# A change to a kernel

A Trainium2 kernel in Tile. Each change is traced through the code before it is run; then its result is given, and at the end why.

## The inputs

From the reference program:

~~~python
kernel_name = 'mk_macaron_d1_jaxref_r4_0ed17a'
~~~

The reference program's inputs, by name, type and shape:

~~~text
L0_attn_x: float32 [4, 1024, 512]
L0_attn_W_in: float32 [2048, 512]
L0_attn_conv_w: float32 [1024, 4]
L0_attn_conv_b: float32 [1024]
L0_attn_Wx: float32 [160, 1024]
L0_attn_dt_ln_w: float32 [128]
L0_attn_b_ln_w: float32 [16]
L0_attn_c_ln_w: float32 [16]
L0_attn_Wdt: float32 [1024, 128]
L0_attn_dt_bias: float32 [1024]
L0_attn_A: float32 [1024, 16]
L0_attn_D: float32 [1024]
L0_attn_Wout: float32 [512, 1024]
L0_ffn_gate_w: float32 [1408, 512]
L0_ffn_up_w: float32 [1408, 512]
L0_ffn_down_w: float32 [512, 1408]
L0_ffn_gate_s: float32 [1408]
L0_ffn_up_s: float32 [1408]
L0_ffn_down_s: float32 [512]
~~~

## The kernel

This version passes the check below.

~~~python
from contextlib import ExitStack
import concourse.bass as bass
import concourse.tile as tile
from concourse import mybir
from concourse.masks import make_identity
from concourse._compat import with_exitstack
F32 = mybir.dt.float32
AF = mybir.ActivationFunctionType
ALU = mybir.AluOpType
PSUM = bass.MemoryType.PSUM
P = 128
B, L, H = 4, 1024, 512
I, N, K, R = 1024, 16, 4, 128
INTER = 1408
EPS = 1e-5
KH = H // P
NI = I // P
NF = INTER // P
T = 256
J = T // P
CPB = L // T
NCS = B * CPB
Q = 32
S = P // Q
NS = N // S
BC = 2 * N
RO = R + BC
HEAD = 10
LEAD = 13
BEGUN = 7
THREE = (1, 3, 5, 8, 10, 12)
RING = 15
@with_exitstack
def macaron_kernel(ctx: ExitStack, tc: tile.TileContext, a: dict, out: bass.AP):
    nc = tc.nc
    const = ctx.enter_context(tc.tile_pool(name="const", bufs=1))
    small = ctx.enter_context(tc.tile_pool(name="small", bufs=4))
    p1 = ctx.enter_context(tc.tile_pool(name="p1", bufs=1))
    p2 = ctx.enter_context(tc.tile_pool(name="p2", bufs=2))
    p3 = ctx.enter_context(tc.tile_pool(name="p3", bufs=3))
    p4 = ctx.enter_context(tc.tile_pool(name="p4", bufs=4))
    p8 = ctx.enter_context(tc.tile_pool(name="p8", bufs=8))
    ring = ctx.enter_context(tc.tile_pool(name="ring", bufs=RING))
    dram = ctx.enter_context(tc.tile_pool(name="scratch", bufs=1, space=bass.MemoryType.DRAM))
    dram4 = ctx.enter_context(tc.tile_pool(name="scratch4", bufs=4, space=bass.MemoryType.DRAM))
    ps_a = ctx.enter_context(tc.tile_pool(name="ps_a", bufs=4, space=PSUM))
    ps_y = ctx.enter_context(tc.tile_pool(name="ps_y", bufs=1, space=PSUM))
    ps_m = ctx.enter_context(tc.tile_pool(name="ps_m", bufs=3, space=PSUM))
    yps = ps_y.tile([P, 2, T], F32, name="yps")
    ident = const.tile([P, P], F32, name="ident")
    make_identity(nc, ident)
    neg_half = const.tile([P, 4], F32, name="neg_half")
    nc.gpsimd.memset(neg_half, -0.5)
    fold = const.tile([P, Q], F32, name="fold")
    nc.vector.tensor_tensor(fold, ident[:, 0:Q], ident[:, Q : 2 * Q], ALU.add)
    for s in range(2, S):
        nc.vector.tensor_tensor(fold, fold, ident[:, s * Q : (s + 1) * Q], ALU.add)
    gate_s = const.tile([P, NF], F32, name="gate_s")
    up_s = const.tile([P, NF], F32, name="up_s")
    conv_w = const.tile([P, NI, K], F32, name="conv_w")
    conv_b = const.tile([P, NI], F32, name="conv_b")
    dt_b = const.tile([P, NI], F32, name="dt_b")
    d_w = const.tile([P, NI], F32, name="d_w")
    a_w = const.tile([P, NI * S, NS], F32, name="a_w")
    ln_w = const.tile([P, RO], F32, name="ln_w")
    ds2 = const.tile([P, H], F32, name="ds2")
    w_x = const.tile([P, NI, RO], F32, name="w_x")
    w_dt = const.tile([P, I], F32, name="w_dt")
    state = const.tile([P, NI * S, NS], F32, name="state")
    g_all = const.tile([P, NI, T], F32, name="g")
    back = const.tile([P, KH, K - 1], F32, name="back")
    def load_small():
        nc.scalar.dma_start(out=gate_s, in_=a["gate_s"])
        nc.scalar.dma_start(out=up_s, in_=a["up_s"])
        for t, n in ((conv_w, "conv_w"), (conv_b, "conv_b"), (dt_b, "dt_bias"), (d_w, "D"), (a_w, "A")):
            nc.scalar.dma_start(out=t, in_=a[n])
        for o, n, m in ((0, "dt_ln_w", R), (R, "b_ln_w", N), (R + N, "c_ln_w", N)):
            nc.scalar.dma_start(out=ln_w[:, o : o + m], in_=a[n].partition_broadcast(P))
        nc.scalar.dma_start(out=ds2, in_=a["down_s"].partition_broadcast(P))
        nc.vector.tensor_scalar(ds2, ds2, 0.5, None, ALU.mult)
    def load(**kw):
        return tc.keep_in_program_order(nc.sync.dma_start(**kw))
    def load_resident():
        load(out=w_x, in_=a["Wx"].rearrange("(k p) o -> p k o", p=P))
        load(out=w_dt, in_=a["Wdt"])
    class Work:
        def __init__(self, cost, vector, emit, blocks=(), until=None, settled=False):
            self.cost, self.vector, self.emit, self.settled = cost, vector, emit, settled
            self.blocks, self.until = blocks, until or self
    queue = []
    given, held = {}, {}
    def fetch():
        while queue and sum(map(len, held.values())) < LEAD:
            w = queue[0]
            got = given.setdefault(id(w), [])
            name, it = w.blocks[len(got)]
            t = ring.tile([P, H], F32, tag="w", name=f"w_{name}")
            load(out=t, in_=a[name][it])
            got.append(t)
            held.setdefault(id(w.until), []).append(t)
            if len(got) == len(w.blocks):
                queue.pop(0)
    stores = []
    def store(out, in_):
        stores.append([0, out, in_])
    def write(age=0):
        while stores and stores[0][0] >= age:
            _, out, in_ = stores.pop(0)
            load(out=out, in_=in_)
    pin = tc.keep_in_program_order
    deferred = []
    def defer(parts, emit):
        deferred.append([parts, emit])
    def passed(entries):
        for e in entries:
            e[0] -= 1
        while deferred and deferred[0][0] <= 0:
            deferred.pop(0)[1]()
    def settle():
        while deferred:
            deferred.pop(0)[1]()
    def do(w):
        if w.settled:
            settle()
        before = list(deferred) if w.cost else []
        if w.blocks:
            got = given.pop(id(w))
            assert len(got) == len(w.blocks)
            w.emit(got)
        else:
            w.emit()
        passed(before)
        held.pop(id(w), None)
        fetch()
        for x in stores:
            x[0] += 1
        write(2)
    NOTHING = Work(0, 0, lambda: None)
    def then(f, *args):
        return Work(0, 0, lambda: f(*args))
    def cols(t):
        return t.rearrange("p (k o) -> p k o", k=KH)
    x1 = [dram.tile([P, H], F32, name=f"x1_{r}") for r in range(B * L // P)]
    x2 = [dram.tile([P, H], F32, name=f"x2_{r}") for r in range(B * L // P)]
    def stats(src, name):
        stt = small.tile([P, nc.vector.BN_STATS_DIM], F32, tag="st", name=f"st{name}")
        mv = small.tile([P, nc.vector.BN_AGGR_DIM], F32, tag="mv", name=f"mv{name}")
        ve = small.tile([P, 1], F32, tag="ve", name=f"ve{name}")
        rs = small.tile([P, 1], F32, tag="rs", name=f"rs{name}")
        nb = small.tile([P, 1], F32, tag="nb", name=f"nb{name}")
        nc.vector.bn_stats(stt, src)
        nc.vector.bn_aggr(mv, stt)
        xn = p3.tile([P, H], F32, tag="xn", name=f"xn{name}")
        def roots():
            pin(nc.gpsimd.tensor_scalar(ve, mv[:, 1:2], EPS, None, ALU.add))
            pin(nc.gpsimd.tensor_tensor(rs, ve, neg_half[:, 0:1], ALU.pow))
            pin(nc.gpsimd.tensor_scalar(nb, mv[:, 0:1], rs, -1.0, ALU.mult, ALU.mult))
        left = [roots, lambda: pin(nc.scalar.activation(xn, src, AF.Identity, bias=nb, scale=rs))]
        def more():
            if left:
                left.pop(0)()
                defer(1, more)
        defer(1, more)
        return xn, left
    def flip(cell, dst, name, more=lambda: None):
        xn, left = cell
        while left:
            left.pop(0)()
        tp = ps_m.tile([P, KH, P], F32, tag="mm", name=f"tp{name}")
        for k in range(KH):
            nc.tensor.transpose(tp[:, k, :], xn[:, k * P : (k + 1) * P], ident)
        def out_of():
            pin(nc.scalar.copy(dst, tp))
            more()
        defer(1, out_of)
    class FFN:
        def __init__(self, name, tiles):
            self.name, self.tiles = name, tiles
            self.n = len(tiles) * P
            self.x = {}
        def load(self):
            if any(stage == 2 for stage, _ in self.tiles):
                settle()
                write()
            for t, (stage, r) in enumerate(self.tiles):
                if t in self.x:
                    continue
                x = self.x[t] = p8.tile([P, H], F32, tag="xf", name=f"xf{self.name}_{t}")
                load(out=x, in_=a["x"][r * P : (r + 1) * P, :] if stage == 1 else x2[r])
        def stats(self, t):
            return stats(self.x[t], f"f{self.name}_{t}")
        def flip(self, xn, t):
            if not hasattr(self, "xT"):
                self.xT = p1.tile([P, KH, 2 * T], F32, tag="fxT", name=f"fxT{self.name}")
            flip(xn, self.xT[:, :, t * P : (t + 1) * P], f"f{self.name}_{t}")
        def product(self, name, it, t):
            o = ps_m.tile([P, 2 * T], F32, tag="mm", name=f"{name}{self.name}_{it}")
            w = cols(t)
            for k in range(KH):
                nc.tensor.matmul(
                    o[:, : self.n], lhsT=w[:, k, :], rhs=self.xT[:, k, : self.n],
                    start=(k == 0), stop=(k == KH - 1),
                )
            return o[:, : self.n]
        def gate(self):
            self.done = 0
            def part(it):
                def emit(w):
                    if it == 0:
                        self.hd = p1.tile([P, NF, 2 * T], F32, tag="hd", name=f"hd{self.name}")
                    gp = self.product("gate_w", it, w[0])
                    nc.scalar.activation(
                        self.hd[:, it, : self.n], gp, AF.Copy, scale=gate_s[:, it : it + 1]
                    )
                    if it % 4 == 3 or it == NF - 1:
                        h = self.hd[:, self.done : it + 1, : self.n]
                        nc.scalar.activation(h, h, AF.Silu)
                        self.done = it + 1
                return Work(KH * self.n, 0, emit, [("gate_w", it)], settled=it == 0)
            return [part(it) for it in range(NF)]
        def up(self):
            def part(it):
                def emit(w):
                    up = self.product("up_w", it, w[0])
                    h = self.hd[:, it, : self.n]
                    nc.vector.scalar_tensor_tensor(h, up, up_s[:, it : it + 1], h, ALU.mult, ALU.mult)
                return Work(KH * self.n, self.n, emit, [("up_w", it)])
            return [part(it) for it in range(NF)]
        def down(self):
            wd = []
            def part(t):
                def emit(w=None):
                    wd.extend(w or [])
                    nm = f"{self.name}_{t}"
                    op = ps_m.tile([P, H], F32, tag="mm", name=f"fo{nm}")
                    for it in range(NF):
                        nc.tensor.matmul(
                            op, lhsT=self.hd[:, it, t * P : (t + 1) * P], rhs=wd[it],
                            start=(it == 0), stop=(it == NF - 1),
                        )
                    x = self.x[t]
                    tmp = p2.tile([P, H], F32, tag="tmp", name=f"tmp{nm}")
                    stage, r = self.tiles[t]
                    def scaled():
                        pin(nc.vector.tensor_tensor(tmp, op, ds2, ALU.mult))
                        defer(1, added)
                    def added():
                        pin(nc.gpsimd.tensor_tensor(x, x, tmp, ALU.add))
                        store(x1[r] if stage == 1 else out[r * P : (r + 1) * P, :], x)
                    defer(1, scaled)
                return Work(NF * H, H, emit, [("down_w", it) for it in range(NF)] if t == 0 else ())
            r = [part(t) for t in range(len(self.tiles))]
            r[0].until, r[0].settled = r[-1], True
            return r
    st = {k: {} for k in range(NCS)}
    def prep_load(k):
        settle()
        write()
        for j in range(J):
            x = st[k]["xi", j] = p4.tile([P, H], F32, tag="xi", name=f"xi{k}_{j}")
            load(out=x, in_=x1[k * J + j])
    def prep_stats(k, j):
        return stats(st[k]["xi", j], f"m{k}_{j}")
    def prep_flip(k, j, xn):
        if j == 0:
            st[k]["xnT"] = p1.tile([P, KH, K - 1 + T], F32, tag="xnT", name=f"mxT{k}")
        xnT = st[k]["xnT"]
        def edges():
            if j == 0 and k % CPB == 0:
                pin(nc.gpsimd.memset(xnT[:, :, 0 : K - 1], 0.0))
            elif j == 0:
                pin(nc.gpsimd.tensor_copy(xnT[:, :, 0 : K - 1], back))
            if j == J - 1:
                pin(nc.gpsimd.tensor_copy(back, xnT[:, :, T : T + K - 1]))
        o = K - 1 + j * P
        flip(xn, xnT[:, :, o : o + P], f"m{k}_{j}", edges)
    def prep_conv(k):
        def part(i):
            def emit(w):
                if i == 0:
                    st[k]["u"] = p2.tile([P, NI, T], F32, tag="u", name=f"u{k}")
                u = st[k]["u"]
                hp = ps_m.tile([P, 512], F32, tag="mm", name=f"hp{k}_{i}")
                w = cols(w[0])
                for kk in range(KH):
                    nc.tensor.matmul(
                        hp[:, : K - 1 + T], lhsT=w[:, kk, :], rhs=st[k]["xnT"][:, kk, :],
                        start=(kk == 0), stop=(kk == KH - 1),
                    )
                nc.scalar.activation(
                    u[:, i, :], hp[:, 0:T], AF.Identity,
                    bias=conv_b[:, i : i + 1], scale=conv_w[:, i, 0:1],
                )
                def taps():
                    for q in range(1, K):
                        pin(nc.vector.scalar_tensor_tensor(
                            u[:, i, :], hp[:, q : q + T], conv_w[:, i, q : q + 1], u[:, i, :],
                            ALU.mult, ALU.add,
                        ))
                    if i == NI - 1:
                        defer(1, lambda: pin(nc.scalar.activation(u, u, AF.Silu)))
                defer(1, taps)
            return Work(KH * T, 4 * T, emit, [("W_in", i)], settled=i == 0)
        return [part(i) for i in range(NI)]
    def prep_params(k):
        d = st[k]
        sn = [None] * J
        parts = ((0, R), (R, N), (R + N, N))
        def product(j):
            def emit():
                if j == 0:
                    d["sp"] = ps_m.tile([P, J, T], F32, tag="mm", name=f"sp{k}")
                sp = d["sp"]
                for i in range(NI):
                    nc.tensor.matmul(
                        sp[:, j, :RO], lhsT=d["u"][:, i, j * P : (j + 1) * P], rhs=w_x[:, i, :],
                        start=(i == 0), stop=(i == NI - 1),
                    )
                if j == J - 1:
                    scaled(sp)
            return Work(NI * RO, H, emit, settled=j == 0)
        def scaled(sp):
            todo = []
            for j in range(J):
                nm = f"{k}_{j}"
                sq = p1.tile([P, RO], F32, tag="sq", name=f"sq{nm}")
                ss = small.tile([P, 3], F32, tag="ss", name=f"ss{nm}")
                rr = small.tile([P, 3], F32, tag="rr", name=f"rr{nm}")
                sn[j] = p2.tile([P, RO], F32, tag="sn", name=f"sn{nm}")
                for q, (o, m) in enumerate(parts):
                    nc.scalar.activation(
                        sq[:, o : o + m], sp[:, j, o : o + m], AF.Square, accum_out=ss[:, q : q + 1]
                    )
                nc.gpsimd.tensor_scalar(ss[:, 0:1], ss[:, 0:1], 1.0 / R, EPS, ALU.mult, ALU.add)
                nc.gpsimd.tensor_scalar(ss[:, 1:3], ss[:, 1:3], 1.0 / N, EPS, ALU.mult, ALU.add)
                nc.gpsimd.tensor_tensor(rr, ss, neg_half[:, 0:3], ALU.pow)
                todo.append((j, rr))
            def weigh():
                for j, rr in todo:
                    for q, (o, m) in enumerate(parts):
                        pin(nc.vector.scalar_tensor_tensor(
                            sn[j][:, o : o + m], sp[:, j, o : o + m], rr[:, q : q + 1],
                            ln_w[:, o : o + m], ALU.mult, ALU.mult,
                        ))
            defer(1, weigh)
        def turn():
            tsT = d["tsT"] = p1.tile([P, T], F32, tag="tsT", name=f"tsT{k}")
            bcT = p1.tile([BC, T], F32, tag="bcT", name=f"bcT{k}")
            t1 = ps_m.tile([P, 2, T], F32, tag="mm", name=f"t1{k}")
            for j in range(J):
                c = slice(j * P, (j + 1) * P)
                nc.tensor.transpose(t1[:, 0, c], sn[j][:, 0:R], ident)
                nc.tensor.transpose(t1[0:BC, 1, c], sn[j][:, R:RO], ident)
            nc.vector.tensor_copy(tsT, t1[:, 0, :])
            nc.vector.tensor_copy(bcT, t1[0:BC, 1, :])
            row = dram4.tile([BC // S, S, T], F32, tag="bcd", name=f"bcd{k}")
            load(out=row.rearrange("g s t -> (g s) t"), in_=bcT)
            bc = d["bc"] = p2.tile([P, BC // S, T], F32, tag="bc", name=f"bc{k}")
            for s in range(S):
                load(
                    out=bc[s * Q : (s + 1) * Q],
                    in_=row[:, s, :].unsqueeze(0).to_broadcast([Q, BC // S, T]),
                )
            d["ready"] = True
        return [product(j) for j in range(J)] + [NOTHING, Work(2 * J * P, H, turn, settled=True)]
    def head(k, i):
        d = st[k]
        nm = f"{k}_{i}"
        dp = ps_m.tile([P, 2, T], F32, tag="mm", name=f"dp{nm}")
        z = p1.tile([P, 2, T], F32, tag="z", name=f"z{nm}")
        e = p1.tile([P, 2, T], F32, tag="e", name=f"e{nm}")
        lg = p1.tile([P, 2, T], F32, tag="lg", name=f"lg{nm}")
        dd = p2.tile([P, 2, 2, T], F32, tag="dd", name=f"dd{nm}")
        de = dd[:, :, 0, :]
        def products():
            for q in range(2):
                nc.tensor.matmul(
                    dp[:, q, :], lhsT=w_dt[:, (i + q) * P : (i + q + 1) * P], rhs=d["tsT"],
                    start=True, stop=True,
                )
        def split():
            for q in range(2):
                b = dt_b[:, i + q : i + q + 1]
                pin(nc.scalar.activation(z[:, q, :], dp[:, q, :], AF.Abs, bias=b))
                pin(nc.scalar.activation(dd[:, q, 0, :], dp[:, q, :], AF.Relu, bias=b))
        def logs():
            pin(nc.scalar.activation(z, z, AF.Exp, scale=-1.0))
            pin(nc.scalar.activation(lg, z, AF.Ln, bias=1.0))
        def correct():
            pin(nc.gpsimd.tensor_tensor(e, e, z, ALU.subtract))
            pin(nc.gpsimd.tensor_tensor(lg, lg, e, ALU.subtract))
        def complete():
            pin(nc.gpsimd.tensor_tensor(de, de, lg, ALU.add))
            pin(nc.gpsimd.tensor_tensor(dd[:, :, 1, :], de, d["u"][:, i : i + 2, :], ALU.mult))
            d["dd", i] = dd[:, 0]
            d["dd", i + 1] = dd[:, 1]
        return [
            products,
            split,
            logs,
            lambda: pin(nc.gpsimd.tensor_scalar(e, z, 1.0, 1.0, ALU.add, ALU.subtract)),
            correct,
            complete,
        ]
    def rows(k, i):
        row = st[k]["row", i] = dram4.tile([S, Q, 2 * T], F32, tag="row", name=f"row{k}_{i}")
        load(out=row.rearrange("j p t -> (j p) t"), in_=st[k]["dd", i].rearrange("p a t -> p (a t)"))
    def spread(k, i):
        rep = st[k]["rep", i] = p2.tile([P, S, 2, T], F32, tag="rep", name=f"rep{k}_{i}")
        for s in range(S):
            load(
                out=rep[s * Q : (s + 1) * Q].rearrange("p j a t -> p j (a t)"),
                in_=st[k]["row", i].rearrange("j p t -> p j t"),
            )
    def gate(k):
        def part(i):
            def emit(w):
                assert k == 0 or ("gated", i) in st[k - 1]
                gp = ps_m.tile([P, 512], F32, tag="mm", name=f"gp{k}_{i}")
                w = cols(w[0])
                for kk in range(KH):
                    nc.tensor.matmul(
                        gp[:, :T], lhsT=w[:, kk, :], rhs=st[k]["xnT"][:, kk, K - 1 :],
                        start=(kk == 0), stop=(kk == KH - 1),
                    )
                nc.scalar.copy(g_all[:, i, :], gp[:, :T])
                if i == NI - 1:
                    nc.scalar.activation(g_all, g_all, AF.Silu)
            return Work(KH * T, 0, emit, [("W_in", NI + i)])
        return [part(i) for i in range(NI)]
    def unit(k, i, g):
        d = st[k]
        rep = d["rep", i]
        first, last = k % CPB == 0, k % CPB == CPB - 1
        nm = f"{k}_{i}_{g}"
        b0 = i * S
        if g == 0:
            d["yp"] = yps[:, i % 2, :]
        yp = d["yp"]
        pr = p3.tile([P, S, T], F32, tag="pr", name=f"pr{nm}")
        for h in range(0, S, 2):
            hs = slice(h, h + 2)
            da = ps_a.tile([P, 2, T], F32, tag="da", name=f"da{nm}_{h}")
            sb = p4.tile([P, 2, T], F32, tag="sb", name=f"sb{nm}_{h}")
            for j in range(2):
                nc.scalar.activation(
                    da[:, j, :], rep[:, h + j, 0, :], AF.Exp, scale=a_w[:, b0 + h + j, g : g + 1]
                )
            nc.gpsimd.tensor_tensor(
                sb, rep[:, hs, 1, :], d["bc"][:, g : g + 1, :].to_broadcast([P, 2, T]), ALU.mult
            )
            for j in range(2):
                nc.vector.tensor_tensor_scan(
                    da[:, j, :], da[:, j, :], sb[:, j, :],
                    0.0 if first else state[:, b0 + h + j, g : g + 1], ALU.mult, ALU.add,
                )
            if not last:
                nc.scalar.copy(state[:, b0 + h : b0 + h + 2, g : g + 1], da[:, :, T - 1 : T])
            if chores:
                chores.pop(0)()
            nc.vector.tensor_tensor(
                pr[:, hs, :], da, d["bc"][:, NS + g : NS + g + 1, :].to_broadcast([P, 2, T]), ALU.mult
            )
        summed.append((k, i, g, yp, pr))
    summed = []
    def add_up():
        k, i, g, yp, pr = summed.pop(0)
        for j in range(S):
            nc.tensor.matmul(
                yp[j * Q : (j + 1) * Q, :], lhsT=fold, rhs=pr[:, j, :],
                start=(g == 0), stop=(g == NS - 1),
            )
        if g == NS - 1:
            u = st[k]["u"][:, i, :]
            nc.vector.scalar_tensor_tensor(u, u, d_w[:, i : i + 1], yp, ALU.mult, ALU.add)
    def gated(k, i):
        u = st[k]["u"][:, i, :]
        pin(nc.gpsimd.tensor_tensor(u, u, g_all[:, i, :], ALU.mult))
        st[k]["gated", i] = True
    def tail_load(k):
        for j in range(J):
            x = st[k]["xo", j] = p4.tile([P, H], F32, tag="xi", name=f"xo{k}_{j}")
            load(out=x, in_=x1[k * J + j])
    def tail(k):
        wo = []
        def part(j):
            def emit(w=None):
                wo.extend(w or [])
                assert all(("gated", i) in st[k] for i in range(NI))
                x = st[k]["xo", j]
                op = ps_m.tile([P, H], F32, tag="mm", name=f"op{k}_{j}")
                for i in range(NI):
                    nc.tensor.matmul(
                        op, lhsT=st[k]["u"][:, i, j * P : (j + 1) * P], rhs=wo[i],
                        start=(i == 0), stop=(i == NI - 1),
                    )
                nc.vector.tensor_tensor(x, x, op, ALU.add)
                if k + 1 < NCS:
                    store(x2[k * J + j], x)
            return Work(NI * H, H, emit, [("Wout", i) for i in range(NI)] if j == 0 else (), settled=j == 0)
        r = [part(j) for j in range(J)]
        r[0].until = r[-1]
        return r
    def weave(xs, by):
        r = []
        for n, w in enumerate(xs):
            r.append(w)
            r += by[n : n + 1]
        return r, by[len(xs) :]
    def flips(f, prep):
        seq = [(f, t) for t in range(len(f.tiles))] if f else []
        if prep is not None:
            seq += [(None, j) for j in range(J)]
        xn = {}
        def begin(n):
            if n < len(seq):
                of, t = seq[n]
                xn[n] = of.stats(t) if of else prep_stats(prep, t)
        def start():
            begin(0)
            begin(1)
        def part(n):
            def emit():
                of, t = seq[n]
                if of:
                    of.flip(xn[n], t)
                else:
                    prep_flip(prep, t, xn[n])
                begin(n + 2)
            return Work(KH * P, H if n + 2 < len(seq) else 0, emit)
        return [Work(0, 2 * H, start)] + [part(n) for n in range(len(seq))]
    first = [(1, r) for r in range(J, NCS * J)]
    second = [(2, r) for r in range((NCS - 1) * J)]
    beside = {}
    for k in range(NCS):
        m = 3 if k in THREE else 4
        ones = min(len(first), 4 if k == 0 else 3 if k == 1 else 2)
        twos = m - ones
        beside[k] = [first.pop(0) for _ in range(ones)] + [second.pop(0) for _ in range(twos)]
        done_1 = NCS * J - len(first)
        assert done_1 >= min(NCS, k + 3) * J
        assert all(r < (k - 1) * J for stage, r in beside[k] if stage == 2)
    last = second + [(2, r) for r in range((NCS - 1) * J, NCS * J)]
    ffn = {k: FFN(k, beside[k]) for k in range(NCS)}
    def end_load():
        for j in range(J):
            end.x[len(end.tiles) - J + j] = st[NCS - 1]["xo", j]
        end.load()
    def background(k):
        f = ffn[k]
        if k == 0:
            down, turn, params = f.down(), flips(None, 1), prep_params(1)
            ready[k] = params[-1]
            return (
                weave(gate_0[BEGUN:] + f.up(), gate(0))[0] + down[:J]
                + [then(prep_load, 1), turn[0]] + weave(down[J:], turn[1:])[0] + [then(ffn[1].load)]
                + weave(prep_conv(1), flips(ffn[1], None))[0] + [NOTHING] + params
            )
        prep = k + 1 if k + 1 < NCS else None
        gates, out_of = gate(k), tail(k - 1)
        turn = flips(None, prep) if prep is not None else []
        conv = params = []
        if prep is not None:
            conv, params = prep_conv(prep), prep_params(prep)
            ready[k] = params[-1]
        parts = [then(tail_load, k - 1)]
        if prep is not None:
            parts.append(then(prep_load, k + 1))
        parts += turn[:1]
        p = [NOTHING] * 4 + gates + turn[1:] + out_of + conv
        tiles = f.gate() + f.up()
        p = [p[n : n + 2] for n in range(0, len(p), 2)]
        p += [[NOTHING]] * 4 + [[w] for w in params]
        turn = flips(ffn[k + 1], None) if k + 1 < NCS else []
        for n, w in enumerate(tiles):
            parts.append(w)
            for q in p[n : n + 1]:
                parts += q
            if n == len(tiles) - NF and k + 1 < NCS:
                parts.append(then(ffn[k + 1].load))
            if n == len(tiles) - NF and k + 1 == NCS:
                parts.append(then(tail_load, k))
                parts.append(then(end_load))
            if n == len(tiles) - 2:
                parts += turn[:1]
        w, turn = weave(turn[1:2] + f.down(), [NOTHING] + turn[2:])
        return parts + w + turn
    ready = {}
    start = FFN("p", [(1, r) for r in range(J)])
    down, gate_0 = start.down(), ffn[0].gate()
    turn_f, turn_m = flips(ffn[0], None), flips(None, 0)
    front = flips(start, None) + start.gate() + [then(load_resident)] + start.up()
    front += [down[0], turn_f[0], down[1], then(prep_load, 0)] + turn_f[1:] + [gate_0[0], gate_0[1]]
    front += [turn_m[0], gate_0[2]] + turn_m[1:] + prep_conv(0)
    front += weave(gate_0[3:BEGUN], prep_params(0))[0]
    beside_scan = [background(k) for k in range(NCS)]
    end = FFN("e", last)
    turn = flips(end, None)
    back_end = tail(NCS - 1) + turn + end.gate() + end.up() + end.down()
    for w in front + [w for b in beside_scan for w in b] + back_end:
        if w.blocks:
            queue.append(w)
    start.load()
    load_small()
    fetch()
    ffn[0].load()
    for w in front:
        do(w)
    chores = head(0, 0)
    while chores:
        chores.pop(0)()
    for i in range(2):
        rows(0, i)
        spread(0, i)
    chores = head(0, 2)
    while chores:
        chores.pop(0)()
    units = NI * NS
    unit_t, unit_v = 3 * T // 2, S * 3 * T
    for k in range(NCS):
        more = k + 1 < NCS
        parts, n, done, vector = list(beside_scan[k]), 0, 0, 0
        total = sum(w.cost for w in parts) + units * unit_t
        total_v = sum(w.vector for w in parts) + units * unit_v
        upto = parts.index(ready[k]) + 1 if more else 0
        length = len(parts)
        def step():
            w = parts.pop(0)
            do(w)
            return w.cost, w.vector
        def ahead(tiles):
            return k + (i + tiles) // NI, (i + tiles) % NI
        for i in range(NI):
            for g in range(NS):
                unit(k, i, g)
                if i == 0 and k:
                    gated(k - 1, NI - NS + g)
                if len(summed) > 1:
                    add_up()
                n += 1
                done, vector = done + unit_t, vector + unit_v
                while parts and (
                    done * total_v < vector * total
                    or (length - len(parts)) * (units - HEAD) < upto * min(n, units - HEAD)
                ):
                    c, v = step()
                    done, vector = done + c, vector + v
                k2, i2 = ahead(2)
                if i % 2 == 0 and g == 2 and k2 < NCS:
                    assert not chores
                    rows(k2, i2)
                    rows(k2, i2 + 1)
                k2, i2 = ahead(3)
                if i % 2 == 1 and g == 1 and k2 < NCS:
                    while more and i2 == 0 and ready[k] in parts:
                        c, v = step()
                        done, vector = done + c, vector + v
                    chores += head(k2, i2)
                    chores.pop(0)()
            k2, i2 = ahead(2)
            if k2 < NCS:
                spread(k2, i2)
            if i >= 4:
                gated(k, i - 4)
        add_up()
        if not more:
            for i in range(NI - NS, NI):
                gated(k, i)
        for w in parts:
            do(w)
    for w in back_end:
        do(w)
    settle()
    write()
def _blocks(w):
    o, h = w.shape
    return w.reshape(o // P, P, h // P, P).transpose(0, 3, 2, 1)
def _columns(v):
    v = v.reshape(-1, P, *v.shape[1:])
    return v.swapaxes(0, 1)
def _scan_blocks(v):
    v = v.reshape(I // Q, Q, NS, S)
    return v.transpose(3, 1, 0, 2).reshape(P, I // Q, NS)
_LAYOUTS = {
    "x": ("L0_attn_x", lambda v: v.reshape(B * L, H)),
    "W_in": ("L0_attn_W_in", _blocks),
    "conv_w": ("L0_attn_conv_w", _columns),
    "conv_b": ("L0_attn_conv_b", _columns),
    "Wx": ("L0_attn_Wx", lambda v: v.T),
    "dt_ln_w": ("L0_attn_dt_ln_w", lambda v: v),
    "b_ln_w": ("L0_attn_b_ln_w", lambda v: v),
    "c_ln_w": ("L0_attn_c_ln_w", lambda v: v),
    "Wdt": ("L0_attn_Wdt", lambda v: v.T),
    "dt_bias": ("L0_attn_dt_bias", _columns),
    "A": ("L0_attn_A", _scan_blocks),
    "D": ("L0_attn_D", _columns),
    "Wout": ("L0_attn_Wout", lambda v: v.T.reshape(NI, P, H)),
    "gate_w": ("L0_ffn_gate_w", _blocks),
    "up_w": ("L0_ffn_up_w", _blocks),
    "down_w": ("L0_ffn_down_w", lambda v: v.T.reshape(NF, P, H)),
    "gate_s": ("L0_ffn_gate_s", _columns),
    "up_s": ("L0_ffn_up_s", _columns),
    "down_s": ("L0_ffn_down_s", lambda v: v),
}
def kernel(**inputs):
    import numpy as np
    import concourse.bacc as bacc
    from concourse.bass_utils import run_bass_kernel_spmd
    nc = bacc.Bacc("TRN2", target_bir_lowering=False, num_devices=1)
    arrays, aps = {}, {}
    for name, (given, layout) in _LAYOUTS.items():
        v = np.ascontiguousarray(layout(np.asarray(inputs[given])))
        arrays[f"in_{name}_dram"] = v
        aps[name] = nc.dram_tensor(f"in_{name}_dram", v.shape, mybir.dt.from_np(v.dtype), kind="ExternalInput").ap()
    out = nc.dram_tensor("out_0_dram", (B * L, H), F32, kind="ExternalOutput").ap()
    with tile.TileContext(nc) as tc:
        macaron_kernel(tc, aps, out)
    r = run_bass_kernel_spmd(nc, [arrays], core_ids=[0])
    return r.results[0]["out_0_dram"].reshape(B, L, H)
~~~

## The check

Each version is built for the chip and then run in the instruction-level simulator with its race detector on. The run must end, and the outputs must be finite and agree with the reference within bounds. A version can fail by a data race, a semaphore race, a deadlock, NaN or inf, wrong values, a read of memory that it has not written, or a refusal by the build. The simulator fills memory that was never written with NaN and refuses most reads of bytes that still belong to an earlier tile. Tile gives a tile its slot at its first write; tiles of one tag take their slots in the order in which the code first writes them, while other ready work may be reordered; a deadlock over slots is found when the kernel is built.

## Change 1, to the kernel above

~~~diff
--- before.py
+++ after.py
@@ -354,14 +354,17 @@
             nc.vector.tensor_copy(tsT, t1[:, 0, :])
             nc.vector.tensor_copy(bcT, t1[0:BC, 1, :])
             row = dram4.tile([BC // S, S, T], F32, tag="bcd", name=f"bcd{k}")
-            load(out=row.rearrange("g s t -> (g s) t"), in_=bcT)
             bc = d["bc"] = p2.tile([P, BC // S, T], F32, tag="bc", name=f"bc{k}")
-            for s in range(S):
-                load(
-                    out=bc[s * Q : (s + 1) * Q],
-                    in_=row[:, s, :].unsqueeze(0).to_broadcast([Q, BC // S, T]),
-                )
-            d["ready"] = True
+            def out_of():
+                load(out=row.rearrange("g s t -> (g s) t"), in_=bcT)
+            def back_in():
+                for s in range(S):
+                    load(
+                        out=bc[s * Q : (s + 1) * Q],
+                        in_=row[:, s, :].unsqueeze(0).to_broadcast([Q, BC // S, T]),
+                    )
+            defer(2, out_of)
+            defer(3, back_in)
         return [product(j) for j in range(J)] + [NOTHING, Work(2 * J * P, H, turn, settled=True)]
     def head(k, i):
         d = st[k]
@@ -398,6 +401,8 @@
             products,
             split,
             logs,
+            lambda: None,
+            lambda: None,
             lambda: pin(nc.gpsimd.tensor_scalar(e, z, 1.0, 1.0, ALU.add, ALU.subtract)),
             correct,
             complete,
@@ -606,6 +611,7 @@
     ffn[0].load()
     for w in front:
         do(w)
+    settle()
     chores = head(0, 0)
     while chores:
         chores.pop(0)()
~~~

### Trace

1. The diff, in order.
 - `turn` in `prep_params`: the DRAM store of `bcT` to `row` (tag "bcd", dram4, bufs=4) moves into `out_of`. The four loads of `bc` (tag "bc", p2, 2 slots, [128, 8, 256]) move into `back_in`. They are queued with `defer(2, ...)` and `defer(3, ...)`, and `d["ready"]` goes.
 - `head`: two `lambda: None` entries go between `logs` and the `e` step, so the list has 8 entries instead of 6.
 - Main body: `settle()` after the `front` loop.

2. `d["ready"]`: does anything read it? The loop uses the separate dict `ready` (`ready[k] = params[-1]`). No printed line reads `d["ready"]`, so its removal changes nothing.

3. Head padding: does `assert not chores` still hold? S = 4 and `range(0, S, 2)` gives two pops per unit; NS = 4 units per i.
 - `head` is appended at odd i, g == 1, after that unit, and one entry is popped at once, leaving 7.
 - Units g=2 and g=3 pop 4, leaving 3. At i+1, g=0 pops 2, leaving 1. At g=1 the first half pops `complete`, leaving 0.
 - The assert and `rows(k2, i2)` run after unit g=2 of i+1. The list is already empty and `d["dd", i]` is set.
 - ahead(3) from odd i and ahead(2) from i+1 both name i+3 of the odd i, the same pair. The first trip, i=0 g=2 of k=0, uses `head(0, 2)`, which is drained before the loop.
 The assert holds with one unit to spare.

4. Does the longer life of the head tiles hurt? `dp` is read by `split`, which sits before the padding, so its PSUM slot is freed when it was. `z`, `e` and `lg` have one slot each; the next head begins two values of i later, after `complete` has been emitted. `dd` has two slots, and its readers (`rows`) come at g=2. No new cycle appears here.

5. How the deferral counts. `do` takes `before = list(deferred) if w.cost else []`, calls `emit`, then `passed(before)`. Entries added by the emit itself are not in `before`. So `turn` leaves [2, out_of] and [3, back_in] untouched on its own pass, and `passed` pops only entries at 0 or less. They are emitted only after later Works with nonzero cost, or by a `settle()`.

6. The front, chunk 0. `front` ends with `weave(gate_0[3:BEGUN], prep_params(0))[0]`: four gate Works against four params Works, so `turn` of chunk 0 is the very last Work. The new `settle()` runs right after it. The store to `row`, then the four loads of `bc`, are emitted before `unit(0, 0, 0)`. The slices s*32 to s*32+32 for s=0..3 cover all 128 partitions. RAW through the DRAM tile is tracked and both DMAs are in program order. Chunk 0 is sound.

7. A middle chunk, say k=3. `tiles` has 22 Works. `p` is 4 NOTHING + 8 gates + 2 flips + 2 tail parts + 8 conv = 24, thus 12 pairs. Four single NOTHINGs and four params follow, 20 entries in all. `turn` follows tile 19. Tile 20 has cost KH * n, so the counts become 1 and 2. Tile 21 makes them 0 and 1, which emits `out_of`. Then comes the flip or `down[0]`; `r[0].settled` is True for `down[0]`, so `settle()` emits `back_in` at the latest there. `for w in parts: do(w)` drains all parts before k=4 starts. Chunk 4's `bc` is thus written in program order before `unit(4, 0, 0)`.

8. The last chunks. For k=15, `prep` is None, so no params exist. For k=14, the same list as step 7 applies, with three or four down Works. Nothing is left over.

9. Chunk k=0 of the loop has its own list. `background(0)` returns `... + weave(prep_conv(1), flips(ffn[1], None))[0] + [NOTHING] + params`. Its last Work is `params[-1]`, which is `turn` of chunk 1. Is anything emitted behind it that would count down or settle?
 - At i=5, g=1, ahead(3) gives (1, 0), and `while more and i2 == 0 and ready[k] in parts` steps until `turn` is done, if it was not already. Then `parts` is empty.
 - `turn` has `settled=True`, but `do` calls `settle()` before the emit, when `out_of` and `back_in` do not yet exist.
 - The remaining units of k=0, `head`, `rows`, `spread`, `add_up` and `gated` call neither `do` nor `settle`.
 - The closing `for w in parts: do(w)` has nothing to run. The new `settle()` was before the k loop and does not repeat.
 So at the end of k=0, `deferred` holds [2, out_of] and [3, back_in] of chunk 1.

10. Who reads first in k=1? The loop calls `unit(1, 0, 0)` before any step of parts. It executes `nc.gpsimd.tensor_tensor(sb, rep[:, hs, 1, :], d["bc"][:, g : g + 1, :]...)` and later `d["bc"][:, NS + g ...]`. The name `d["bc"]` exists because `turn` assigned it, so there is no KeyError, but no instruction has written tile `bc1`. Is there another writer? Only `back_in` writes it, and the first chance is `prep_load(2)`, whose `settle()` stands in `parts` of k=1, stepped after this unit. The program therefore reads `bc1` before its first write.

11. Could scheduling save it? Tile derives the dependency from the traced order: this read precedes the write, so the later load is at most a WAR against the read, and nothing makes the read wait for the data. Slot allocation happens at first write, so the reader's tile has no slot of its own yet. Chunk 0's `bc0` does not supply the bytes under this name. How the check words this is not in the printed lines; the fault is a read of a tile not yet written.

12. Other consumers: `head(1, 0)` reads `tsT`, which is still written inside `turn` by `tensor_copy`, so it is sound. `bcT` is held longer in its single slot, but the next `turn` settles first, which orders its reader before the next write.

13. Weighing: steps 3, 4, 6, 7 and 12 close. Steps 9 and 10 give a fault on every schedule, in the hand-over from k=0 to k=1, because `turn` is the last Work there and no settle follows. The forecast is a read of never-written memory by `unit(1, 0, 0)`; the less likely forms are a deadlock over the unallocated slot or NaN onward.

Verdict before the run: it reads memory that it has not written, or goes out of bounds (chance of passing: 4 in 100).

### Result

The version read memory that it had not written, or went out of bounds.

~~~text
RuntimeError: Attempt to read data for sbuf tensor bc1_1979 (id: 342) accessed memory that's uninitialized
~~~

## Trying a fix

Steps 9 and 10 found this fault: the sbuf tensor `bc1_1979` (id 342) is chunk 1's `bc`, whose `back_in` is still in `deferred` when `unit(1, 0, 0)` reads it. A repair must flush after chunk 1's `turn`, within chunk 0's work. Only `background(0)` ends on it, so its list takes the flush.

~~~diff
--- before.py
+++ after.py
@@ -560,5 +560,5 @@
                 weave(gate_0[BEGUN:] + f.up(), gate(0))[0] + down[:J]
                 + [then(prep_load, 1), turn[0]] + weave(down[J:], turn[1:])[0] + [then(ffn[1].load)]
-                + weave(prep_conv(1), flips(ffn[1], None))[0] + [NOTHING] + params
+                + weave(prep_conv(1), flips(ffn[1], None))[0] + [NOTHING] + params + [then(settle)]
             )
         prep = k + 1 if k + 1 < NCS else None
~~~

The last entry of `background(0)` now emits `out_of` and `back_in`, and the closing loop over `parts` runs it before k=1 at the latest. `ready[0]` and `upto` still mark `turn`, and no cost is added. Both DMAs join the ordered queue later, where `bc1` takes the second of two slots. Later chunks flush at `down[0]`, and the padded head drains before `rows`. A hidden slot deadlock is the remaining risk, and it looks small. Chance of passing: 90 in 100.

The patched version passed the check.

The run confirms that a flush behind chunk 1's `turn` cures the fault, and no slot deadlock showed; the patched version was not run on a chip. `turn` settles before its own emit, so the flush holds only `out_of` and `back_in` and adds no needless order. It gives up their counts of 2 and 3 for chunk 1. "Both DMAs" in the text before the run are five: the one store in `out_of` and the four loads in `back_in`. Nor do later chunks wait for `down[0]`: the first flip, a Work with a cost just before it, brings `back_in` to 0 and emits it. "A repair must flush … within chunk 0's work" is too strict: a `settle()` at the top of the k pass also precedes `unit(1, 0, 0)`.

## Why change 1 failed

The deciding rule is Tile's, not one of the chip: Tile orders accesses as traced, and a read traced ahead of the only writer has no producer to wait for. In the passing kernel `turn` issued the store and the loads itself, so every later unit was traced behind them.

A chip would be harmed too: the unit would multiply whatever bytes the slot held (not run).

The trace in hindsight. Steps 9 and 10 decided it, and both hold. Recounted: 8 head entries leave 7, 3, 1, 0; 12 pairs plus 4 plus 4 give 20 entries against 22 tiles; `front` ends with chunk 0's `turn`. The failing run settles the doubt left in steps 11 and 13: the build found no deadlock over the slot, and the fault came out as an uninitialized read. Step 11's account of how a reader with no earlier writer is treated was partly a guess, as it says of the wording. The patched version bears out steps 3, 6 and 7: the padded head, chunk 0 and the later chunks needed no further mending.

To carry over. When emission moves into a queue drained by later work items, check the last items of every list: an entry that the items left after it cannot count down to 0 needs a drain before the next pass reads its result, and a drain done before the item's own emit does not count.
